# A change to a kernel

A Trainium2 kernel in raw Bass. Each change is traced through the code before it is run; then its result is given, and at the end why.

## The inputs

From the reference program:

~~~python
kernel_name = 'mk_macaron_d2_jaxref_r8_bc59e0'
~~~

The reference program's inputs, by name, type and shape:

~~~text
L0_attn_x: float32 [8, 256, 128]
L0_attn_w_in: float32 [8, 16, 16]
L0_attn_b_in: float32 [8, 16]
L0_attn_w_a: float32 [8, 16, 16]
L0_attn_b_a: float32 [8, 16]
L0_attn_a_param: float32 [128]
L0_ffn_Wr: float32 [8, 128]
L0_ffn_W1: float32 [8, 512, 128]
L0_ffn_b1: float32 [8, 512]
L0_ffn_W2: float32 [8, 128, 512]
L0_ffn_b2: float32 [8, 128]
L1_attn_Wqkv: float32 [128, 384]
L1_attn_bqkv: float32 [384]
L1_attn_Wproj: float32 [128, 128]
L1_attn_bproj: float32 [128]
L1_attn_w1: float32 [1, 32]
L1_attn_b1: float32 [32]
L1_attn_w2: float32 [32, 16]
L1_attn_b2: float32 [16]
L1_attn_c_param: float32 []
L1_attn_L_multiplier: float32 []
L1_ffn_Wqkv: float32 [6, 128, 3072]
L1_ffn_q_scale: float32 [6, 64]
L1_ffn_k_scale: float32 [6, 64]
L1_ffn_Wo: float32 [6, 1024, 128]
L1_ffn_ln_g: float32 [6, 128]
L1_ffn_ln_b: float32 [6, 128]
L1_ffn_W1: float32 [6, 128, 682]
L1_ffn_b1: float32 [6, 682]
L1_ffn_W2: float32 [6, 341, 128]
L1_ffn_b2: float32 [6, 128]
~~~

## The kernel

This version passes the check below. Parts that the changes do not touch are left out, as marked.

~~~python
import numpy as np
import concourse.bass as bass
from concourse import mybir
from contextlib import ExitStack
FP32 = mybir.dt.float32
BF16 = mybir.dt.bfloat16
FP32R = mybir.dt.float32r
ALU = mybir.AluOpType
ACT = mybir.ActivationFunctionType
AX = mybir.AxisListType
P = 128
B, T = 8, 256
# ... lines 13 to 21 left out
NH, HD, BW = 16, 8, 32
HV = HD + 2
INIT_L = 512.0
DEPTH, HEADS, DH, WIN = 6, 16, 64, 32
INNER = HEADS * DH
DI = int(P * 4 * 2 / 3)
HG = 4
GJ = HEADS // HG
UP = 2 * GJ
NP = B // 2
UL = NP * UP
# ... lines 33 to 120 left out
def moe_phase(nc, res, d, M, XN):
    bank, ident = res["bank"], res["ident"]
    with ExitStack() as ctx:
# ... lines 124 to 151 left out
        up, act_d, down, weighed, added = sem("moe_up"), sem("moe_act"), sem("moe_down"), sem("moe_weighed"), sem("moe_added")
# ... lines 153 to 156 left out
        with nc.Block() as block:
# ... lines 158 to 176 left out
            def _(act):
                act.wait_ge(dch, 2)
                nc.scalar.activation(pr[:, :, :], lg[:, :, :], ACT.Exp).then_inc(lgd, 1)
                for q in range(TILES // 4):
                    act.wait_ge(combT_d, q + 1)
                    nc.scalar.activation(combT[:, q * CH:(q + 1) * CH], bank[1 + q][0:EXPERTS, :],
                                         ACT.Copy).then_inc(combT_e, 1)
            @block.vector
            def _(dve):
# ... lines 186 to 190 left out
                L = bank[0][:, 0:TE].rearrange("p (t e) -> p t e", e=EXPERTS)
# ... lines 192 to 220 left out
        with nc.Block() as block:
# ... lines 222 to 236 left out
            def _(pe):
# ... lines 238 to 245 left out
                def out(e, par, c, first):
# ... lines 247 to 252 left out
                    i.then_inc(down, 1)
                def pair(k, first):
                    for par in range(2):
                        for c in range(NC):
                            hidden(k * 2 + par, par, c, first)
                            if c:
                                out(k * 2 + par, par, c - 1, first)
                            elif par or not first:
                                e_before = k * 2 + (par - 1)
                                out(e_before, 1 - par, NC - 1, False)
                pair(0, True)
                with pe.Fori(1, EXPERTS // 2) as k:
                    pair(k, False)
                out(EXPERTS - 1, 1, NC - 1, False)
            @block.scalar
            def _(act):
                def gelus(e, par, c, first):
                    if not (first and c < 2 and par == 0):
                        act.wait_ge(down, idx(e, c) - 1)
                    if c == 0:
                        act.wait_ge(w_ld[par], (e - par) * 24 + 48)
                    for f in range(FB):
                        act.wait_ge(up, idx(e, c) * FB + (f + 1))
                        nc.scalar.activation(H[:, c % 2, f * CH:(f + 1) * CH], bank[f][:, :], ACT.Gelu,
                                             bias=bb[:, par, f:f + 1]).then_inc(act_d, 1)
                def pair(k, first):
                    for par in range(2):
                        for c in range(NC):
                            gelus(k * 2 + par, par, c, first)
                pair(0, True)
                with act.Fori(1, EXPERTS // 2) as k:
                    pair(k, False)
            @block.vector
            def _(dve):
                def weigh(k, par, c, first):
                    e = k * 2 + par
                    if c == 0:
                        dve.wait_ge(cb_ld[par], k * 16 + 16)
                        dve.wait_ge(w_ld[par], k * 48 + 48)
                    dve.wait_ge(down, idx(e, c) + 1)
                    if not (first and par == 0 and c < 2):
                        dve.wait_ge(added, idx(e, c) - 1)
                    nc.vector.scalar_tensor_tensor(out=tmp[:, c % 2, :], in0=bank[4 + c % 2][:, :],
                                                   scalar=bb[:, par, FB:FB + 1], in1=cbc[:, par, c * CH:(c + 1) * CH],
                                                   op0=ALU.add, op1=ALU.mult).then_inc(weighed, 1)
                for par in range(2):
                    for c in range(NC):
                        weigh(0, par, c, True)
                with dve.Fori(1, EXPERTS // 2) as k:
                    for par in range(2):
                        for c in range(NC):
                            weigh(k, par, c, False)
# ... lines 305 to 430 left out
def local_transformer_phase(nc, res, d, X):
    bank, avg, eps, ident = res["bank"], res["avg"], res["eps"], res["ident"]
    A, TB, V_, PT_, F_, W_ = bank[0:2], bank[2], bank[2], bank[5], bank[6], bank[7]
# ... lines 434 to 437 left out
    with ExitStack() as ctx:
# ... lines 439 to 446 left out
        wraw = sb("lt_wraw", [P, GJ, GROUPCOLS])
# ... lines 448 to 463 left out
        vv = sb("lt_vv", [P, 2, 2, HG * DH])
# ... lines 465 to 476 left out
        wrld, wold = [[sem(f"lt_{n}{j}") for j in range(GJ)] for n in ("wrld", "wold")]
# ... lines 478 to 481 left out
        ptT, ptE, pvd, oTe, wod, xup = [sem("lt_" + n) for n in ("ptT", "ptE", "pvd", "oTe", "wod", "xup")]
        vp, vE, vst, xcd, xsd = [sem("lt_" + n) for n in ("vp", "vE", "vst", "xcd", "xsd")]
        vld = [sem(f"lt_vld{k}") for k in range(4)]
        fmean, fdev, fsq, fvar, flog, frs = [sem("lt_f" + n) for n in ("mean", "dev", "sq", "var", "log", "rs")]
        fn1, fn2, fhi, flo = [sem("lt_f" + n) for n in ("n1", "n2", "hi", "lo")]
        fg, fgd, fa, fhd, fy, fx = [sem("lt_f" + n) for n in ("g", "gd", "a", "hd", "y", "x")]
# ... lines 488 to 496 left out
            sp.dma_start(dst[:, :], src.rearrange("a p n -> (a p) n")).then_inc(s, 16)
        def high_group(act, layer, j):
            act.wait_ge(wrld[j], layer * 16 + 16)
            nc.scalar.activation(wh[:, j * GROUPCOLS:(j + 1) * GROUPCOLS], wraw[:, j, :], ACT.Copy).then_inc(whigh, 1)
        def low_group(pool, layer, j):
            c = slice(j * GROUPCOLS, (j + 1) * GROUPCOLS)
            pool.wait_ge(whigh, layer * GJ + (j + 1))
# ... lines 504 to 509 stand in the diff
            nc.gpsimd.tensor_tensor(w1l[:, :], w1[:, :], w1h[:, :].bitcast(FP32), ALU.subtract).then_inc(w1low, 1)
        with nc.Block() as block:
            @block.sync
            def _(sp):
                for j in range(GJ):
                    load_group(sp, 0, j)
                qs = bass.AP(tensor=d["lt_qs"].tensor, offset=0, ap=[[0, P], [1, DEPTH * 4 * DH]])
                sp.dma_start(gl[:, :, :].rearrange("p k n -> p (k n)"), qs).then_inc(qsld, 16)
                sp.wait_ge(ipad, 1)
                sp.dma_start(d["v_scratch"][:, 0:WIN, :].rearrange("n p c -> p n c"),
                             vv[0:WIN, :, :, :].rearrange("p n t c -> p (n t) c")).then_inc(ist, 16)
                load_columns(sp, w1, "lt_w1", 0, 0, w1ld)
                for j in range(GJ):
# ... lines 523 to 528 left out
            def _(act):
                for j in range(GJ):
# ... lines 531 to 542 left out
            def _(pool):
                nc.gpsimd.memset(vv[0:WIN, :, :, :], 0.0).then_inc(ipad, 1)
                nc.gpsimd.memset(qkT[:, :, :, 0:WIN], 0.0)
                for j in range(GJ):
                    low_group(pool, 0, j)
                low_up(pool, 0)
        def unit(layer, s):
            while s < 0:
                layer, s = layer - 1, s + UL
            while s >= UL:
                layer, s = layer + 1, s - UL
            if isinstance(layer, int) and not 0 <= layer < DEPTH:
                return None
            return layer, s
        def back(u, k):
            return unit(u[0], u[1] - k)
        def ahead(u, k):
            return unit(u[0], u[1] + k) or (DEPTH - 1, UL - 1)
        def pair(layer, p):
            u = unit(layer, p * UP)
            return u and (u[0], u[1] // UP)
        def chunk(layer, s, after):
            return None if (s - after) % UP else pair(layer, (s - after) // UP)
        def next_layer(layer, s, after, j):
            u = unit(layer, s - after - j)
            return None if u is None or u[1] or (isinstance(layer, int) and layer == DEPTH) else u[0] + 1
        def upto(eng, s, u, n=1, per=1):
            if u is not None:
                eng.wait_ge(s, u[0] * (UL * per) + (u[1] * per + n))
        def upto_pair(eng, s, c, n=1, per=1):
            if c is not None:
                eng.wait_ge(s, c[0] * (NP * per) + (c[1] * per + n))
        def level(eng, u):
            if u is None or isinstance(u[0], int):
                return u and u[0] * UL + (u[1] + 1)
            return eng.compute_val(u[0] * UL + (u[1] + 1))
        def level_pair(eng, c):
            n = c[0] * (4 * NP) + (4 * c[1] + 4)
            return n if isinstance(n, int) else eng.compute_val(n)
        def stream(eng, slot, tail):
            for s in range(UL):
                slot(0, s)
            with eng.Fori(1, DEPTH) as layer:
                for s in range(UL):
                    slot(layer, s)
            for s in range(tail):
                slot(DEPTH, s)
        def batch(u):
            return u[1] // GJ
# ... lines 592 to 595 left out
        with nc.Block() as block:
            @block.sync
            def _(sp):
                def spread(u):
                    k = u[1] % 4
                    upto(sp, vE, u)
                    rows = d["v_scratch"][k, WIN:WIN + T, :]
                    sp.dma_start(rows.rearrange("(t p) c -> p t c", t=2), vv[:, u[1] % 2, :, :]).then_inc(vst, 16)
                    upto(sp, vst, u, 16, 16)
# ... lines 605 to 608 left out
                def reload(layer, s):
                    later = not (isinstance(layer, int) and layer == 0)
                    if s == 16:
                        for j in range(GJ):
                            sp.wait_ge(wlow, layer * GJ + (j + 1))
                            load_group(sp, layer + 1, j)
                    if later and 2 <= s < 2 + GJ:
                        upto(sp, wod, unit(layer, s - 2 - GJ))
# ... lines 617 to 620 left out
                    if later and s == 8:
                        sp.wait_ge(fn2, layer * NP)
                        load_columns(sp, fva, "lt_fv", layer, 0, fvald)
                    if later and s == 16:
                        sp.wait_ge(fx, layer * (4 * NP))
                        load_columns(sp, fvb, "lt_fv", layer, 2, fvbld)
                        sp.wait_ge(fy, layer * NP)
                        load_columns(sp, w2, "lt_w2", layer, 0, w2ld)
                def slot(L, s):
                    u1 = unit(L, s - 1)
                    if u1:
                        spread(u1)
                    if not isinstance(L, int) or L < DEPTH:
                        reload(L, s)
                stream(sp, slot, 1)
                for j in range(GJ):
                    sp.wait_ge(wrld[j], 16 * (DEPTH + 1))
            @block.tensor
            def _(pe):
                def project(u, t):
                    j, half = u[1] % GJ, batch(u) % 2
# ... lines 642 to 644 left out
                    if u[1] < GJ:
                        pe.wait_ge(wlow, u[0] * GJ + (j + 1))
                    upto(pe, sqd[t], back(u, 1))
                    upto(pe, rotd[t], back(u, 1), 2, 2)
                    c = slice(j * GROUPCOLS, j * GROUPCOLS + 512)
                    exact_product(nc, A[t][:, :], x, (wh[:, c], wl[:, c])).then_inc(qkp[t], 1)
                def turn(u, t):
                    upto(pe, qkd[t], u)
                    if t == 0:
                        upto(pe, vE, u)
                    else:
                        upto(pe, tE[0], u)
                    for q in range(4):
                        ins = nc.tensor.transpose(TB[:, q * P:(q + 1) * P], t1[:, u[1] % 2, t, q * P:(q + 1) * P], ident[:, :])
                    ins.then_inc(tT[t], 1)
                def values(u):
                    j, half = u[1] % GJ, batch(u) % 2
                    upto(pe, tE[1], back(u, 1))
                    c = slice(j * GROUPCOLS + 512, (j + 1) * GROUPCOLS)
                    for t in range(2):
                        ins = exact_product(nc, V_[:, t * HG * DH:(t + 1) * HG * DH],
                                            (xh[:, half, t, :], xl[:, half, t, :]), (wh[:, c], wl[:, c]))
                    ins.then_inc(vp, 1)
                def scores(u):
                    par = u[1] % 2
                    here, read, taken = level(pe, u), level(pe, back(u, 1)), level(pe, back(u, 3))
# ... lines 671 to 687 left out
                def turn_weights(u):
                    pe.wait_ge(vld[u[1] % 4], u[0] * (UL * 8) + (u[1] // 4 * 32 + 32))
                    if u[1] % UP == 5:
                        upto_pair(pe, fgd, pair(u[0], (u[1] - 13) // UP), 2, 3)
                    upto(pe, pnd, u)
                    upto(pe, ptE, back(u, 1))
                    for c in range(4):
                        ins = nc.tensor.transpose(PT_[:, c * P:(c + 1) * P],
                                                  pb[:, u[1] % 4, 2 * c:2 * c + 2, :].rearrange("p r k -> p (r k)"), ident[:, :])
                    ins.then_inc(ptT, 1)
                def weigh(u):
                    k = u[1] % 4
                    read, taken, turned = level(pe, ahead(u, 2)), level(pe, back(u, 1)), level(pe, u)
# ... lines 701 to 715 left out
                    ins.then_inc(pvd, 1)
                def merge(u):
                    j = u[1] % GJ
                    if u[1] < GJ:
                        pe.wait_ge(wold[j], u[0] * 16 + 16)
                    upto(pe, oTe, u)
                    if j == 0 and unit(u[0], u[1] - 1):
                        pe.wait_ge(xup, u[0] * (2 * B) + 2 * batch(u))
                    for r in range(2):
                        ins = nc.tensor.matmul(W_[:, 0:T], wo[:, (2 * j + r) * P:(2 * j + r + 1) * P], oT[:, u[1] % 2, r, :],
                                               start=(j == 0 and r == 0), stop=(j == GJ - 1 and r == 1), skip_group_check=True)
                    ins.then_inc(wod, 1)
                def mean(c):
                    upto_pair(pe, fhd, pair(c[0], c[1] - 1), 2, 3)
# ... lines 730 to 743 stand in the diff
                        upto_pair(pe, fgd, c, 1, 3)
                    if c[1] == 0:
                        pe.wait_ge(w1low, c[0] + 1)
                    into = PT_ if k == 1 else F_
                    exact_product(nc, into[0:n, :], (w1h[:, DI + o:DI + o + n], w1l[:, DI + o:DI + o + n]),
                                  (rh[:, :], rl[:, :])).then_inc(fg, 1)
                def linear(c, k):
                    o, n = DB[k]
                    if k == 0:
                        upto_pair(pe, fgd, c, 3, 3)
# ... lines 754 to 760 stand in the diff
                def down(c):
                    upto_pair(pe, fhd, c, 3, 3)
                    if c[1] == 0:
                        pe.wait_ge(w2ld, c[0] * 16 + 16)
                    upto_pair(pe, fhd, c, 3, 3)
                    for k, (o, n) in enumerate(DB):
                        ins = nc.tensor.matmul(F_[:, :], w2[0:n, k * P:(k + 1) * P], hh[0:n, k, :], start=(k == 0), stop=(k == 2))
# ... lines 768 to 818 stand in the diff
                def square_of(u, t):
                    upto(act, qkp[t], u)
                    upto(act, ssd[t], back(u, 1))
                    nc.scalar.activation(sq[:, t, :], A[t][:, :], ACT.Square).then_inc(sqd[t], 1)
                def take_turned(u, t):
                    upto(act, tT[t], u)
                    upto(act, simd, back(u, 2))
                    nc.scalar.activation(qkT[:, u[1] % 2, :, WIN + t * P:WIN + (t + 1) * P],
                                         TB.rearrange("p (a n) -> p a n", a=4), ACT.Copy).then_inc(tE[t], 1)
                def first_guess(u):
# ... lines 829 to 832 left out
                    upto(act, rnd, back(u, 2))
                    nc.scalar.activation(y0[:, par, :], y0[:, par, :], ACT.Exp, scale=-0.5,
                                         bias=res["ln1024"][:, 0:1]).then_inc(y0d, 1)
                def exponentials(u, e):
                    par = u[1] % 2
                    upto(act, mxd, u)
                    upto(act, rdd, back(u, 2))
                    for c in range(4 * e, 4 * e + 4):
                        p = pb[:, u[1] % 4, c, :]
                        ins = nc.scalar.activation(p, p, ACT.Exp, bias=mx[:, par, c:c + 1], accum_out=sm[:, par, c:c + 1])
                    ins.then_inc(expd, 1)
                def take_weights(u):
                    upto(act, ptT, u)
# ... lines 846 to 856 stand in the diff
                    nc.scalar.activation(oT[:, u[1] % 2, :, :], O2, ACT.Copy).then_inc(oTe, 1)
                def square_deviation(c):
                    upto_pair(act, fdev, c)
                    nc.scalar.activation(sqf[:, :], dev[:, :], ACT.Square).then_inc(fsq, 1)
                def inverse_deviation(c):
                    upto_pair(act, fvar, c)
                    nc.scalar.activation(sqf[:, :], F_[:, :], ACT.Ln, bias=eps[:, 0:1]).then_inc(flog, 1)
                    upto_pair(act, flog, c)
                    upto_pair(act, flo, pair(c[0], c[1] - 1))
                    nc.scalar.activation(rs[:, :], sqf[:, :], ACT.Exp, scale=-0.5).then_inc(frs, 1)
                def high(c):
                    upto_pair(act, fn2, c)
                    upto_pair(act, fa, pair(c[0], c[1] - 1), 3, 3)
                    nc.scalar.activation(rh[:, :], rs[:, :], ACT.Copy).then_inc(fhi, 1)
                def gelus(c):
                    if c[1] == 0:
                        act.wait_ge(fvbld, c[0] * 16 + 16)
                    for k, (o, n) in enumerate(DB):
                        upto_pair(act, fg, c, (1, 2, 3)[k], 3)
                        upto_pair(act, fhd, pair(c[0], c[1] - 1), k + 1, 3)
                        into = PT_ if k == 1 else F_
# ... lines 878 to 916 stand in the diff
                        high_group(act, next_layer(L, s, 30, 0), 0)
                    if next_layer(L, s, 30, 1) is not None:
                        high_group(act, next_layer(L, s, 30, 1), 1)
                    if next_layer(L, s, 30, 2) is not None:
                        high_group(act, next_layer(L, s, 30, 2), 2)
                    if next_layer(L, s, 30, 3) is not None:
                        high_group(act, next_layer(L, s, 30, 3), 3)
                nc.scalar.preload_act_table_set("natural_log_exp_and_others")
                stream(act, slot, 10)
            @block.vector
            def _(dve):
                def table(u, t, cs):
                    o = (2 * t + cs) * 2 * DH
                    if not isinstance(u[0], int):
                        return tab[:, bass.ds(u[0] * (8 * DH) + o, 2 * DH)]
                    return tab[:, u[0] * 8 * DH + o:u[0] * 8 * DH + o + 2 * DH]
                def sine(u, t):
                    upto(dve, sqd[t], u)
                    upto(dve, padd[t], back(u, 1))
                    a4 = A[t][:, :].rearrange("p (w h u c) -> p w h u c", w=2, u=2, c=DH // 2)
                    o4 = t2[:, t, :].rearrange("p (w h u c) -> p w h u c", w=2, u=2, c=DH // 2)
                    s4 = table(u, t, 1).rearrange("p (w u c) -> p w u c", w=2, u=2).unsqueeze(2).to_broadcast([P, 2, HG, 2, DH // 2])
                    nc.vector.tensor_tensor(o4, a4[:, :, :, ::-1, :], s4, ALU.mult).then_inc(rotd[t], 1)
                def cosine(u, t):
                    upto(dve, sqd[t], u)
                    upto(dve, tT[t], back(u, 2))
                    c3 = table(u, t, 0).rearrange("p (w c) -> p w c", w=2).unsqueeze(2).to_broadcast([P, 2, HG, DH])
                    nc.vector.tensor_tensor(t1[:, u[1] % 2, t, :].rearrange("p (w h c) -> p w h c", w=2, c=DH),
                                            A[t][:, :].rearrange("p (w h c) -> p w h c", w=2, c=DH), c3, ALU.mult).then_inc(rotd[t], 1)
                def lengths(u, t):
                    upto(dve, sqd[t], u)
                    nc.vector.tensor_reduce(ss[:, u[1] % 2, 8 * t:8 * t + 8], sq[:, t, :].rearrange("p (h c) -> p h c", c=DH),
                                            AX.X, ALU.add).then_inc(ssd[t], 1)
                def floor(u):
                    upto(dve, ssd[0], u)
                    upto(dve, ssd[1], u)
                    nc.vector.tensor_tensor(vm[:, u[1] % 2, :], ss[:, u[1] % 2, :], res["tiny"][:, :], ALU.max).then_inc(vmd, 1)
                def newton(u):
# ... lines 955 to 960 left out
                    upto(dve, qkd[0], back(u, 2))
                    upto(dve, qkd[1], back(u, 2))
                    nc.vector.scalar_tensor_tensor(out=rn[:, par, :], in0=yb[:, par, :], scalar=-3.0, in1=y0[:, par, :],
                                                   op0=ALU.add, op1=ALU.mult).then_inc(rnd, 1)
                def mask_scores(u):
                    upto(dve, simd, u)
                    upto(dve, ptT, back(u, 4))
                    nc.vector.tensor_tensor(pb[:, u[1] % 4, :, :].rearrange("p (e g) k -> p e g k", e=2), S2,
                                            mask[:, :, :].unsqueeze(1).to_broadcast([P, 2, 4, 2 * WIN]), ALU.add).then_inc(mskd, 1)
                def maxima(u):
                    upto(dve, mskd, u)
                    upto(dve, expd, back(u, 2), 2, 2)
                    nc.vector.tensor_reduce(mx[:, u[1] % 2, :], pb[:, u[1] % 4, :, :], AX.X, ALU.max, negate=True).then_inc(mxd, 1)
                def inverse_sums(u):
# ... lines 975 to 980 stand in the diff
                        x = X[lo:lo + 64, batch(u) * XS + sh:batch(u) * XS + sh + T]
                        nc.vector.tensor_tensor(x, W_[lo:lo + 64, 0:T], x, ALU.add).then_inc(xup, 1)
                def deviation(c):
                    upto_pair(dve, fmean, c)
                    nc.vector.tensor_tensor(two(dev[:, :]), xs(c), two(F_[:, :]), ALU.subtract).then_inc(fdev, 1)
                def normalise(c):
                    upto_pair(dve, frs, c)
                    if c[1] == 0:
                        dve.wait_ge(fvald, c[0] * 16 + 16)
                    nc.vector.tensor_tensor(rs[:, :], dev[:, :], rs[:, :], ALU.mult).then_inc(fn1, 1)
                    upto_pair(dve, fn1, c)
                    nc.vector.tensor_scalar(rs[:, :], rs[:, :], fva[:, 0:1], fva[:, 1:2], ALU.mult, ALU.add).then_inc(fn2, 1)
                def product(c, k):
                    o, n = DB[k]
                    upto_pair(dve, fa, c, k + 1, 3)
                    upto_pair(dve, fgd, c, k + 1, 3)
                    upto_pair(dve, fy, pair(c[0], c[1] - 1))
                    nc.vector.scalar_tensor_tensor(out=hh[0:n, k, :], in0=F_[0:n, :], scalar=fvb[0:n, 1 + k:2 + k],
                                                   in1=gl[0:n, k, :], op0=ALU.add, op1=ALU.mult).then_inc(fhd, 1)
                def update(c):
                    upto_pair(dve, fy, c)
                    for i in range(2):
                        for lo, sh in ((0, 0), (64, 1)):
                            b = 2 * c[1] + i
                            x = X[lo:lo + 64, b * XS + sh:b * XS + sh + T]
# ... lines 1006 to 1053 stand in the diff
                    half = b % 2
                    x = X[:, b * XS:b * XS + T]
                    nc.gpsimd.tensor_copy(xh[:, half, :, :].rearrange("p t n -> p (t n)"), x).then_inc(xcd, 1)
                    nc.gpsimd.tensor_copy(xc[:, :], x).then_inc(xcd, 1)
                    pool.wait_ge(xcd, layer * (2 * B) + (2 * b + 2))
                    nc.gpsimd.tensor_tensor(xl[:, half, :, :].rearrange("p t n -> p (t n)"), xc[:, :],
                                            xh[:, half, :, :].rearrange("p t n -> p (t n)").bitcast(FP32),
                                            ALU.subtract).then_inc(xsd, 1)
                def next_batch(u):
                    if u[1] % GJ == 1:
                        n = unit(u[0], u[1] - 1 + GJ)
                        if n is None:
                            return
                        read, c = level(pool, back(u, 2)), pair(n[0] - 1, n[1] // UP)
                        ready = c and level_pair(pool, c)
                        pool.wait_ge(xsd, 1)
                        if read is not None:
                            pool.wait_ge(vp, read)
                        if ready is not None:
                            pool.wait_ge(fx, ready)
                        split_batch(n[0], batch(n))
                def add_turned(u, t):
                    upto(pool, rotd[t], u, 2, 2)
                    o = t1[:, u[1] % 2, t, :]
                    nc.gpsimd.tensor_tensor(o, o, t2[:, t, :], ALU.add).then_inc(padd[t], 1)
                def normalise_qk(u, t):
                    upto(pool, rnd, u)
                    upto(pool, padd[t], u)
                    o = t1[:, u[1] % 2, t, :].rearrange("p (h c) -> p h c", c=DH)
                    nc.gpsimd.tensor_tensor(o, o, rn[:, u[1] % 2, 8 * t:8 * t + 8].unsqueeze(2).to_broadcast([P, 8, DH]),
                                            ALU.mult).then_inc(qkd[t], 1)
                def normalise_weights(u):
                    upto(pool, rdd, u)
                    o = pb[:, u[1] % 4, :, :]
                    nc.gpsimd.tensor_tensor(o, o, rd[:, u[1] % 2, :].unsqueeze(2).to_broadcast([P, 8, 2 * WIN]),
                                            ALU.mult).then_inc(pnd, 1)
                def low(c):
                    upto_pair(pool, fhi, c)
# ... lines 1092 to 1115 stand in the diff
                        low_group(pool, next_layer(L, s, 30, 1), 1)
                    if next_layer(L, s, 30, 2) is not None:
                        low_group(pool, next_layer(L, s, 30, 2), 2)
                    if next_layer(L, s, 30, 3) is not None:
                        low_group(pool, next_layer(L, s, 30, 3), 3)
                split_batch(0, 0)
                stream(pool, slot, 9)
        clear(nc, sems)
def fire_attention_phase(nc, res, d, M, XN):
# ... lines 1125 to 1129 left out
    with ExitStack() as ctx:
# ... lines 1131 to 1153 left out
        vv = sb("fa_vv", [P, 2, 2, NH, HV])
        S = sb("fa_S", [P, 4, 512])
# ... lines 1156 to 1164 left out
        with nc.Block() as block:
# ... lines 1166 to 1177 left out
            def _(pool):
                nc.gpsimd.memset(w2[:, :], 0.0).then_inc(zd, 1)
                nc.gpsimd.memset(vv[:, :, :, :, :], 1.0)
# ... lines 1181 to 1199 left out
        with nc.Block() as block:
# ... lines 1201 to 1207 left out
            def _(dve):
                def distances(r, tiles):
                    if not isinstance(r, int):
                        dve.wait_ge(hd_, r)
                    for i in range(8):
                        ins = nc.vector.tensor_tensor(nd[:, i, :], rel[:, bass.ds(r * -32 + (ROFF - 4 * i), T)]
                                                      if not isinstance(r, int) else rel[:, ROFF - 4 * i:ROFF - 4 * i + T],
# ... lines 1215 to 1228 left out
            def _(act):
                def body(r, tiles):
                    act.wait_ge(ndd, r + 1)
                    if not isinstance(r, int):
# ... lines 1233 to 1236 left out
            def _(pe):
                def body(r, tiles):
                    pe.wait_ge(hd_, r + 1)
                    if not isinstance(r, int):
# ... lines 1241 to 1255 left out
        ptT, ptE, pvd = [sem("fa_" + n) for n in ("ptT", "ptE", "pvd")]
        xbd, projd, qE, kzd, vE = [sem("fa_" + n) for n in ("xbd", "projd", "qE", "kzd", "vE")]
# ... lines 1258 to 1260 left out
        def back(g, k):
            b, i = g
            i -= k
            while i < 0:
                b, i = b - 1, i + G2
            return None if isinstance(b, int) and b < 0 else (b, i)
        def upto(eng, s, q):
            if q is not None:
                eng.wait_ge(s, q[0] * G2 + (q[1] + 1))
# ... lines 1270 to 1276 left out
        def upto_tile(eng, s, tl, k=0):
            if isinstance(tl[0], int) and tl[0] * 4 + tl[1] - k < 0:
                return
            eng.wait_ge(s, tl[0] * 4 + (tl[1] - k + 1))
        def pipeline(eng, slot):
            for i in range(G2):
                slot((0, i), True)
            with eng.Fori(1, B // 2) as b:
                for i in range(G2):
                    slot((b, i), True)
            for i in range(YPR + 1):
                slot((B // 2, i), False)
        def at(g, k, live):
            q = back(g, k)
            return q if q is not None and (live or q[0] == B // 2 - 1 and isinstance(q[0], int)) else None
        with nc.Block() as block:
            @block.gpsimd
            def _(pool):
                def slot(g, live):
                    if live and g[1] % GA == 0:
                        par = g[1] // GA
                        if par or not isinstance(g[0], int):
# ... lines 1299 to 1307 left out
                pipeline(pool, slot)
            @block.tensor
            def _(pe):
                def slot(g, live):
                    if live and g[1] % GA == 1:
                        par = g[1] // GA
                        pe.wait_ge(xbd, g[0] * 2 + (par + 1))
                        if par or not isinstance(g[0], int):
                            pe.wait_ge(kzd, (g[0] * 2 + par) * 4)
                            pe.wait_ge(vE, g[0] * 2 + par)
# ... lines 1318 to 1326 left out
                    if q is not None:
                        upto(pe, expd, q)
                        upto(pe, ptE, back(q, 2))
# ... lines 1330 to 1334 left out
                    if q is not None:
# ... lines 1336 to 1338 left out
                        upto(pe, addd, back(q, 2))
# ... lines 1340 to 1354 left out
                    if q is not None:
# ... lines 1356 to 1358 left out
                        if first:
                            tb = tile_end((q[0], q[1] - q[1] % GA + (GT - 1 if t == 0 else GA - 1)))
                            upto_tile(pe, ond, tb, 1)
                            pe.wait_ge(vE, q[0] * 2 + (par + 1))
                        for k in range(nh):
                            o = bank[4][:, (h0 + k) * HV:(h0 + k + 1) * HV]
                            for kt in range(t + 1):
                                ins = nc.tensor.matmul(o, pT[:, q[1] % 2, k * (t + 1) + kt, :], vv[:, par, kt, h0 + k, :],
                                                       start=(kt == 0), stop=(kt == t), skip_group_check=True)
                        ins.then_inc(pvd, 1)
                pipeline(pe, slot)
            @block.scalar
            def _(act):
                def slot(g, live):
# ... lines 1373 to 1378 left out
                    if q is not None:
                        upto(act, ptT, q)
                        upto(act, pvd, back(q, 2))
                        nc.scalar.activation(pT[:, q[1] % 2, :, :], bank[2 + q[1] % 2][:, :].rearrange("p (h q) -> p h q", h=4),
                                             ACT.Copy).then_inc(ptE, 1)
# ... lines 1384 to 1389 left out
                    if tl is not None:
                        upto_tile(act, oTd, tl)
                        nc.scalar.activation(oT[:, :], bank[5][:, 0:P], ACT.Copy).then_inc(oTe, 1)
# ... lines 1393 to 1397 left out
                pipeline(act, slot)
            @block.vector
            def _(dve):
                def slot(g, live):
                    i, par = g[1] % GA, g[1] // GA
                    if live and i == 1:
                        dve.wait_ge(projd, g[0] * 4 + (2 * par + 2))
                        nc.vector.tensor_tensor(vv[:, par, :, :, 0:HD],
                                                bank[7][:, 0:T].rearrange("p (t h c) -> p t h c", t=2, h=NH),
                                                bv[:, :].rearrange("p (h c) -> p h c", h=NH).unsqueeze(1)
                                                .to_broadcast([P, 2, NH, HD]), ALU.add).then_inc(vE, 1)
# ... lines 1409 to 1418 left out
                    if q is not None:
# ... lines 1420 to 1422 left out
                        upto(dve, ptT, back(q, 4))
# ... lines 1424 to 1429 left out
                    if tl is not None:
                        o = bank[4][:, 0:NH * HV].rearrange("p (h c) -> p h c", h=NH)
                        upto(dve, pvd, q)
# ... lines 1433 to 1443 left out
                pipeline(dve, slot)
# ... lines 1445 to 1523 left out
def kernel(**inputs):
# ... lines 1525 to 1536 left out
    w = g["L1_ffn_Wqkv"].reshape(DEPTH, P, 3, GJ, HG * DH).transpose(0, 1, 3, 2, 4).reshape(DEPTH, P, 3 * INNER)
# ... lines 1538 to 1576 left out
~~~

## The check

Each version is built for the chip and then run in the instruction-level simulator with its race detector on. The run must end, and the outputs must be finite and agree with the reference within bounds. A version can fail by a data race, a semaphore race, a deadlock, NaN or inf, wrong values, a read of memory that it has not written, or a refusal by the build. The simulator fills memory that was never written with NaN and refuses most reads of bytes that still belong to an earlier tile.

## Change 1, to the kernel above

~~~diff
--- before.py
+++ after.py
@@ -504,6 +504,8 @@
             nc.gpsimd.tensor_tensor(wl[:, c], wraw[:, j, :], wh[:, c].bitcast(FP32), ALU.subtract).then_inc(wlow, 1)
         def high_up(act, layer):
             act.wait_ge(w1ld, layer * 16 + 16)
+            if not isinstance(layer, int):
+                act.wait_ge(fa, layer * (3 * NP))
             nc.scalar.activation(w1h[:, :], w1[:, :], ACT.Copy).then_inc(w1high, 1)
         def low_up(pool, layer):
             pool.wait_ge(w1high, layer + 1)
@@ -730,14 +732,14 @@
                     pe.wait_ge(xup, c[0] * (2 * B) + (4 * c[1] + 4))
                     nc.tensor.matmul(two(F_[:, :]), avg[:, :], xs(c), start=True, stop=True).then_inc(fmean, 1)
                 def variance(c):
-                    upto_pair(pe, fx, pair(c[0], c[1] - 1), 4, 4)
+                    upto_pair(pe, fdev, c, 1, 1)
                     upto_pair(pe, fsq, c)
                     nc.tensor.matmul(F_[:, :], avg[:, :], sqf[:, :], start=True, stop=True).then_inc(fvar, 1)
                 def gate(c, k):
                     o, n = DB[k]
                     upto_pair(pe, flo, c)
                     if k == 0:
-                        upto_pair(pe, flog, c, 1, 1)
+                        upto_pair(pe, fx, pair(c[0], c[1] - 1), 4, 4)
                     elif k == 1:
                         upto(pe, ptE, unit(c[0], UP * c[1] + 12))
                     else:
@@ -754,7 +756,7 @@
                     elif k == 1:
                         upto_pair(pe, fhd, c, 1, 3)
                     else:
-                        upto_pair(pe, fdev, pair(c[0], c[1] + 1), 1, 1)
+                        upto_pair(pe, flog, pair(c[0], c[1] + 1), 1, 1)
                         if pair(c[0], c[1] + 1) is None:
                             upto_pair(pe, fhd, c, 2, 3)
                     exact_product(nc, F_[0:n, :], (w1h[:, o:o + n], w1l[:, o:o + n]), (rh[:, :], rl[:, :])).then_inc(fa, 1)
@@ -768,51 +770,50 @@
                     ins.then_inc(fy, 1)
                 def slot(L, s):
                     u0, u1, u2, u4, u5 = unit(L, s), unit(L, s - 1), unit(L, s - 2), unit(L, s - 4), unit(L, s - 5)
-                    c = chunk(L, s, 18)
-                    if c:
-                        linear(c, 0)
-                    c = chunk(L, s, 23)
-                    if c:
-                        down(c)
+                    c = chunk(L, s, 17)
+                    if c:
+                        gate(c, 1)
+                    c = chunk(L, s, 13)
+                    if c:
+                        mean(c)
                     if u0:
                         project(u0, 0)
+                        project(u0, 1)
+                    c = chunk(L, s, 17)
+                    if c:
+                        gate(c, 2)
+                    c = chunk(L, s, 23)
+                    if c:
+                        down(c)
+                    if u2:
+                        turn(u2, 0)
+                    c = chunk(L, s, 17)
+                    if c:
+                        linear(c, 0)
                     c = chunk(L, s, 18)
                     if c:
                         linear(c, 1)
+                    if u5:
+                        weigh(u5)
+                    c = chunk(L, s, 14)
+                    if c:
+                        variance(c)
                     if u2:
                         turn(u2, 1)
+                    if u4:
+                        turn_weights(u4)
                     if u5:
-                        weigh(u5)
+                        merge(u5)
+                    if u2:
+                        scores(u2)
+                    c = chunk(L, s, 16)
+                    if c:
+                        gate(c, 0)
                     if u1:
                         values(u1)
-                    if u0:
-                        project(u0, 1)
-                    c = chunk(L, s, 17)
-                    if c:
-                        gate(c, 1)
                     c = chunk(L, s, 22)
                     if c:
                         linear(c, 2)
-                    if u2:
-                        scores(u2)
-                    c = chunk(L, s, 15)
-                    if c:
-                        variance(c)
-                    if u5:
-                        merge(u5)
-                    c = chunk(L, s, 17)
-                    if c:
-                        gate(c, 2)
-                    if u1:
-                        turn(u1, 0)
-                    if u4:
-                        turn_weights(u4)
-                    c = chunk(L, s, 16)
-                    if c:
-                        gate(c, 0)
-                    c = chunk(L, s, 13)
-                    if c:
-                        mean(c)
                 stream(pe, slot, 16)
             @block.scalar
             def _(act):
@@ -846,11 +847,6 @@
                     upto(act, pvd, back(u, 2))
                     nc.scalar.activation(pT[:, u[1] % 2, :, :], PT_.rearrange("p (c q) -> p c q", c=4),
                                          ACT.Copy).then_inc(ptE, 1)
-                def take_values(u):
-                    upto(act, vp, u)
-                    upto(act, vst, back(u, 2), 16, 16)
-                    upto(act, pvd, back(u, 4))
-                    nc.scalar.activation(vv[:, u[1] % 2, :, :], V_.rearrange("p (t c) -> p t c", t=2), ACT.Copy).then_inc(vE, 1)
                 def take_output(u):
                     upto(act, pvd, u)
                     upto(act, wod, back(u, 2))
@@ -878,39 +874,36 @@
                         nc.scalar.activation(gl[0:n, k, :], into[0:n, :], ACT.Gelu, bias=fvb[0:n, 4 + k:5 + k]).then_inc(fgd, 1)
                     nc.scalar.preload_act_table_set("natural_log_exp_and_others")
                 def slot(L, s):
-                    u0, u1, u2, u3, u4, u5 = unit(L, s), unit(L, s - 1), unit(L, s - 2), unit(L, s - 3), unit(L, s - 4), unit(L, s - 5)
+                    u0, u2, u3, u4, u5 = unit(L, s), unit(L, s - 2), unit(L, s - 3), unit(L, s - 4), unit(L, s - 5)
+                    c = chunk(L, s, 16)
+                    if c:
+                        high(c)
+                    c = chunk(L, s, 17)
+                    if c:
+                        gelus(c)
                     if s == 15 and not isinstance(L, int):
                         high_up(act, L)
+                    if u0:
+                        square_of(u0, 0)
+                    c = chunk(L, s, 14)
+                    if c:
+                        square_deviation(c)
+                    if u2:
+                        take_turned(u2, 0)
+                    if u0:
+                        square_of(u0, 1)
+                    if u5:
+                        take_output(u5)
                     if u2:
                         take_turned(u2, 1)
-                    c = chunk(L, s, 16)
-                    if c:
-                        high(c)
-                    if u0:
-                        square_of(u0, 0)
-                    if u5:
-                        take_output(u5)
+                    c = chunk(L, s, 14)
+                    if c:
+                        inverse_deviation(c)
+                    if u4:
+                        take_weights(u4)
                     if u3:
                         exponentials(u3, 0)
-                    if u1:
-                        take_values(u1)
-                    if u0:
-                        square_of(u0, 1)
-                    c = chunk(L, s, 17)
-                    if c:
-                        gelus(c)
-                    c = chunk(L, s, 14)
-                    if c:
-                        square_deviation(c)
-                    if u3:
                         exponentials(u3, 1)
-                    c = chunk(L, s, 15)
-                    if c:
-                        inverse_deviation(c)
-                    if u1:
-                        take_turned(u1, 0)
-                    if u4:
-                        take_weights(u4)
                     if u0:
                         first_guess(u0)
                     if next_layer(L, s, 30, 0) is not None:
@@ -975,6 +968,11 @@
                     upto(dve, expd, u, 2, 2)
                     upto(dve, pnd, back(u, 2))
                     nc.vector.reciprocal(rd[:, u[1] % 2, :], sm[:, u[1] % 2, :]).then_inc(rdd, 1)
+                def take_values(u):
+                    upto(dve, vp, u)
+                    upto(dve, vst, back(u, 2), 16, 16)
+                    upto(dve, pvd, back(u, 4))
+                    nc.vector.tensor_copy(vv[:, u[1] % 2, :, :], V_.rearrange("p (t c) -> p t c", t=2)).then_inc(vE, 1)
                 def update_x(u):
                     upto(dve, wod, u)
                     for lo, sh in ((0, 0), (64, 1)):
@@ -1006,48 +1004,48 @@
                             nc.vector.scalar_tensor_tensor(out=x, in0=F_[lo:lo + 64, i * T:(i + 1) * T], scalar=fvb[lo:lo + 64, 0:1],
                                                            in1=x, op0=ALU.add, op1=ALU.add).then_inc(fx, 1)
                 def slot(L, s):
-                    u0, u2, u3, u5 = unit(L, s), unit(L, s - 2), unit(L, s - 3), unit(L, s - 5)
+                    u0, u1, u2, u3, u5 = unit(L, s), unit(L, s - 1), unit(L, s - 2), unit(L, s - 3), unit(L, s - 5)
+                    if u3:
+                        maxima(u3)
+                    if u1:
+                        newton(u1)
+                    c = chunk(L, s, 17)
+                    if c:
+                        product(c, 0)
+                    c = chunk(L, s, 15)
+                    if c:
+                        normalise(c)
                     if u0:
                         lengths(u0, 0)
+                        cosine(u0, 0)
+                        lengths(u0, 1)
+                        sine(u0, 1)
+                        floor(u0)
+                    if u5 and u5[1] % GJ == GJ - 1:
+                        update_x(u5)
+                    if u0:
+                        sine(u0, 0)
+                        cosine(u0, 1)
                     c = chunk(L, s, 18)
                     if c:
                         product(c, 1)
-                    if u0:
-                        cosine(u0, 0)
-                        sine(u0, 0)
+                    if u1:
+                        take_values(u1)
+                    c = chunk(L, s, 22)
+                    if c:
+                        product(c, 2)
                     if u2:
                         mask_scores(u2)
-                    c = chunk(L, s, 22)
-                    if c:
-                        product(c, 2)
-                    if u0:
-                        cosine(u0, 1)
-                        lengths(u0, 1)
-                    if u5 and u5[1] % GJ == GJ - 1:
-                        update_x(u5)
-                    c = chunk(L, s, 17)
-                    if c:
-                        product(c, 0)
                     c = chunk(L, s, 13)
                     if c:
                         deviation(c)
-                    if u0:
-                        floor(u0)
                     if u3:
                         inverse_sums(u3)
-                    c = chunk(L, s, 15)
-                    if c:
-                        normalise(c)
-                    if u2:
-                        maxima(u2)
-                    if u0:
-                        sine(u0, 1)
-                        newton(u0)
-                    c = chunk(L, s, 22)
+                    c = chunk(L, s, 23)
                     if c:
                         update(c)
                 dve.wait_ge(fvbld, 16)
-                stream(dve, slot, 15)
+                stream(dve, slot, 16)
             @block.gpsimd
             def _(pool):
                 def split_batch(layer, b):
@@ -1092,24 +1090,22 @@
                     upto_pair(pool, fa, pair(c[0], c[1] - 1), 3, 3)
                     nc.gpsimd.tensor_tensor(rl[:, :], rs[:, :], rh[:, :].bitcast(FP32), ALU.subtract).then_inc(flo, 1)
                 def slot(L, s):
-                    u0, u1, u2, u4 = unit(L, s), unit(L, s - 1), unit(L, s - 2), unit(L, s - 4)
+                    u0, u1, u3 = unit(L, s), unit(L, s - 1), unit(L, s - 3)
+                    c = chunk(L, s, 16)
+                    if c:
+                        low(c)
                     if s == 15 and not isinstance(L, int):
                         low_up(pool, L)
-                    if u2:
-                        normalise_qk(u2, 1)
-                    if u4:
-                        normalise_weights(u4)
-                    if u1:
-                        add_turned(u1, 0)
-                    c = chunk(L, s, 16)
-                    if c:
-                        low(c)
                     if u1:
                         normalise_qk(u1, 0)
+                        normalise_qk(u1, 1)
+                    if u0:
+                        add_turned(u0, 0)
+                        add_turned(u0, 1)
+                    if u3:
+                        normalise_weights(u3)
                     if u0:
                         next_batch(u0)
-                    if u1:
-                        add_turned(u1, 1)
                     if next_layer(L, s, 30, 0) is not None:
                         low_group(pool, next_layer(L, s, 30, 0), 0)
                     if next_layer(L, s, 30, 1) is not None:
~~~

### Trace

1. Hunks in diff order.
 - `high_up`: new wait on `fa` before `w1h` is written.
 - PE `variance`, `gate`, `linear`: the waits guarding F_ (bank 6) change.
 - PE slot: reordered; `turn(.,0)` moves to u2, `linear(c,0)` to 17, `variance` to 14.
 - ACT: `take_values` leaves; `take_turned(.,0)` moves to u2, `inverse_deviation` to 14.
 - DVE: gains `take_values` (bank 2 to `vv`); `newton` moves to u1, `maxima` to u3, `update` to 23, tail to 16.
 - Pool: `normalise_qk` on u1, `add_turned` on u0, `normalise_weights` on u3.

2. Constants: GJ=4, UP=8, NP=4, UL=32. Chunk p takes F_ on PE in this order: mean 8p+13, variance +14, linear2 of p-1 also +14 but later in the slot, down of p-1 +15, gate0 +16, gate2 and linear0 +17, linear1 +18, then mean of p+1 at +21.

3. Is each F_ overwrite preceded by its reader?
 - Mean waits `fhd` of c-1 at 2 of 3, so product 1 has read linear1.
 - Variance waits `fdev` of c, so deviation has read the mean.
 - Linear2 of c-1 waits `flog` of c, the Ln that reads the variance.
 - Down waits `fhd` 3 of 3.
 - Gate0 waits `fx` of c-1 at 4 of 4, all four update reads.
 - Gate2 waits `fgd` 1, linear0 waits `fgd` 3, linear1 waits `fhd` 1.
 Every bank 6 handover has a wait.

4. Ends of that chain. For c=(0,0), `fx` is skipped and gate0 has dropped its own `flog` wait. `flo` follows `fhi`, then `fn2`, `frs`, and `flog`, so the Ln read is still before it. For c=(5,3), linear2 finds no next pair and waits `fhd` 2 of 3. A middle case, c=(L-1,3) at slot (L,14), waits `flog` of (L,0), which ACT produces in that slot from a variance PE issues earlier. Covered.

5. PT_ (bank 5): gate1 at slot 17 now leads and waits `ptE` of unit 12; the last `turn_weights` before it was unit 12 in slot 16. `turn_weights` of unit 13 follows in slot 17 and waits `fgd` 2 of 3. For c=(5,3), unit (6,4) does not exist and the wait vanishes. Unit 31 is nonetheless ordered: `ptE` feeds `weigh`, `pvd`, `take_output`, `merge`, `update_x`, and mean waits `xup`. No collision.

6. Bank 2, TB and V_. In slot s: `turn(u2,0)`, `turn(u2,1)`, `values(u1)`. Turn 0 waits `vE` of u2, made by DVE in slot s-1; turn 1 waits `tE[0]`; values waits `tE[1]` of u2. The new `nc.vector.tensor_copy` has one PSUM input, fp32-sized tile views of equal [P,2,256] shape, and keeps `vp`, `vst` and `pvd`. The Trainium skill's PSUM page lets VectorE read PSUM, and demands that engines on one bank and quadrant be semaphore-guarded; these waits do that.

7. Did ACT lose an order by losing its `vp` wait? `high_group` j at slot 30+j overwrites `wh` columns that `values(28+j)` reads in slot 29+j. Earlier in that ACT slot, `take_turned(u2,0)` with u2=28+j waits `tT[0]`. That transpose is issued after those values, and turn also waited `vE`, hence `vp`. The tensor-engine page states that MATMULs complete in program order. `low_group` follows through `whigh`. The overwrite is ordered.

8. `w1h` and `w1l`: linear2 of (L-1,3) is at slot 46, which is (L,14), and raises `fa` to 12L. `high_up` at (L,15) waits `layer * (3 * NP)` = 12L; `low_up` waits `w1high`. For L=1 that is 12, after all four first-layer pairs. Gates of the old layer were issued before, on the same queue. The new wait is reachable, since PE slot 14 needs nothing from ACT slot 15.

9. Buffers by parity.
 - `cosine(u0,t)` rewrites `t1[u0%2]` and waits `tT[t]` of u2.
 - Pool works u1 (other parity) and u0 after `rotd` 2.
 - `t2` waits `padd` of u1.
 - `newton(u1)` rewrites `rn` after `qkd` of u3; the Exp into `y0` of u0 waits `rnd` of u2.
 - `floor(u0)` writes the parity opposite to u1, after `newton(u2)` ran in slot s-1.
 - `maxima(u3)` waits `mskd`, and `expd` of u5.
 - `rotd[1]` now takes sine first, but waiters ask for both.
 The inner lines of newton are left out.

10. Is there a cycle at slot 17? ACT `gelus` needs gate0 (slot 16), gate1 (head of slot 17) and gate2 (after both projects). The projects wait `sqd` and `rotd` of slot 16. Gelus frees linear0, after `turn(u2,0)`, whose `qkd` and `vE` are from slot 16. Linear0 frees `product(c,0)`, after which DVE runs lengths. Linear1 at 18 waits `fhd` 1 from slot 17. No loop.

11. Slot 14: ACT emits `fsq` before `take_turned(u2,0)`; PE then runs weigh, variance and `turn(u2,1)`. ACT reaches the Ln, and PE ends with linear2. DVE product 2 waits on that linear2 after `take_values`; PE needs for it only `mskd` of the slot before, as far as printed. `update` at 23 waits `down` in the same slot, whose `fhd` 3 is from slot 22. No loop here either; the middle of `scores` and `weigh` is left out, but their levels (u3, u5) are produced earlier under either order.

12. Reloads: SP at (L,16) waits `fx` 16L, met by update of (L-1,3) at slot 47, (L,15), and `fy` 4L from the same slot. Gelus at (L,17) waits `fvbld`. `fn2` 4L is met at (L,7), before SP slot 8.

13. Tails: down and update of (5,3) are at slot 47, tail index 15; PE and DVE both run 16. Gelus is 41, index 9, with tail 10; low is 40, index 8, with tail 9. Nothing is cut.

14. `xh`: `next_batch` waits `vp` of back 2, the last reader of that half. `sqf`, `dev`, `rs`, `rh` and `rl` keep `fvar`, `frs`, `flo` and `fa`, and normalise follows `frs` before the next deviation.

15. Weighing: no fault is found in the printed lines. The riskiest access is ACT's overwrite of `wh` without its former `vp` wait, closed by `upto(act, tT[t], u)` in `take_turned`. The remaining doubt lies in omitted lines. The forecast is that the version passes.

Verdict before the run: it passes the check (chance of passing: 86 in 100).

### Result

The version passed the check. It also gave the right result on a Trainium2 chip.

## Why change 1 passed

A near version failed with a data race:

~~~text
RaceCondition: Single-core race (core 0)
WRITE(lt_w1h_8) without proper synchronization with prior op READ(lt_w1h_8) which is PE instruction #4664, but this WRITE is only synchronized with PE instructions through #4622.
Prior Instruction I-8850 :  PE Matmult out=[dt.float32@ps_set+3072:[[4096, 85], [1, 512]]] in=[dt.float32r@lt_rl_8_set:[[512, 128], [1, 512]], dt.float32r@lt_w1h_8_set+256:[[682, 128], [1, 85]]] start_tensor_calc=False stop_tensor_calc=False tile_size=(128, 128) tile_position=(0, 0) 
[cut]
~~~

From that version to this one:

~~~diff
--- before.py
+++ after.py
@@ -505,4 +505,6 @@
         def high_up(act, layer):
             act.wait_ge(w1ld, layer * 16 + 16)
+            if not isinstance(layer, int):
+                act.wait_ge(fa, layer * (3 * NP))
             nc.scalar.activation(w1h[:, :], w1[:, :], ACT.Copy).then_inc(w1high, 1)
         def low_up(pool, layer):
~~~

The easiest break is the overwrite of `w1h` for the next layer. `linear(c,2)` of pair (L-1,3) reads it in slot 22 + 24 = 46, that is (L,14). ACT runs `high_up` in slot (L,15).

In the earlier kernel PE issued that product before `turn(u1, 0)` and `turn_weights(u4)`. ACT's `take_turned(u1, 0)` and `take_weights(u4)` at the end of the same slot therefore waited for later PE work. Now `linear(c, 2)` closes the PE slot, and no earlier ACT wait reaches it.

The new `act.wait_ge(fa, layer * (3 * NP))` does. Three products for each of four pairs give 12 per layer, so 12L includes that last read. `low_up` follows through `w1high`. The wait can be met, because the product needs `flog` of (L,0) from ACT slot 14, ahead of `high_up`.

The near version lacks only this wait. Its message names the write of `lt_w1h` against a PE read at `+256`, 85 columns wide, into `+3072`, which is 6 × 512: `F_`. 256 + 85 = 341 = `DI`, so this is `linear` with k = 2. The write was synchronized only through #4622, short of #4664. The deciding rule, that the write must be ordered after the read, comes from the code and the message.

The trace in hindsight. Step 8 decided it: the last product at (L,14), `fa` at 12L, and the wait at (L,15). It did not say which old waits the reordering lost, and step 15 named `wh` as the riskiest access, whereas the near run broke on `w1h`.

Step 11 is false in "their levels (u3, u5)": the printed calls give u2, u3 and u5 for `scores`, and u3, u6 and u5 for `weigh`. Its "only `mskd` of the slot before, as far as printed" is false too: no printed PE line waits `mskd`, and the printed PE waits ahead of that product take `rotd`, `vE` and `fdev` from the DVE slot before. All of these are from slot 13, so its conclusion of no loop is not changed by them.

Step 11 also rests on the left-out bodies of those functions, and step 9 on left-out lines of `newton`. The pass settles the doubt about a cycle in the simulator; the chip run also ended with the right result.

To carry over. When a reordering moves the last reader of a single-buffered weight behind the work whose completion the overwriting engine waits for, check that another wait counts that last reader, across the layer boundary too.
